# A change to a kernel

A Trainium2 kernel in raw Bass. Each change is traced through the code before it is run; then its result is given, and at the end why.

## The inputs

From the reference program:

~~~python
kernel_name = 'mk_conv_preact_d4_conv_nchw256_r4_29c0bb'
~~~

The reference program's inputs, by name, type and shape:

~~~text
x: float32 [16, 64, 16, 16]
L0_conv_od1_ca: float32 [16, 64]
L0_conv_od1_fs: float32 [64, 16]
L0_conv_od1_fc: float32 [64, 16]
L0_conv_od1_ff: float32 [64, 16]
L0_conv_od1_fw: float32 [64, 16]
L0_conv_od1_sp: float32 [1, 64, 3, 3]
L0_conv_od1_W: float32 [64, 64]
L0_conv_bn1_g: float32 [64]
L0_conv_bn1_b: float32 [64]
L0_conv_bn1_m: float32 [64]
L0_conv_bn1_v: float32 [64]
L0_conv_od2_ca: float32 [16, 64]
L0_conv_od2_fs: float32 [64, 16]
L0_conv_od2_fc: float32 [64, 16]
L0_conv_od2_ff: float32 [128, 16]
L0_conv_od2_fw: float32 [128, 16]
L0_conv_od2_sp: float32 [1, 64, 3, 3]
L0_conv_od2_W: float32 [128, 64]
L0_conv_bn2_g: float32 [128]
L0_conv_bn2_b: float32 [128]
L0_conv_bn2_m: float32 [128]
L0_conv_bn2_v: float32 [128]
L0_conv_proj_w: float32 [64, 128]
L0_conv_bn3_g: float32 [64]
L0_conv_bn3_b: float32 [64]
L0_conv_bn3_m: float32 [64]
L0_conv_bn3_v: float32 [64]
L0_conv_ca_w1: float32 [4, 64]
L0_conv_ca_w2: float32 [64, 4]
L0_conv_sa_w: float32 [1, 2, 7, 7]
L1_conv_Wk: float32 [64, 64]
L1_conv_bk: float32 [64]
L1_conv_Wq: float32 [64, 64]
L1_conv_bq: float32 [64]
L1_conv_Wv: float32 [64, 64]
L1_conv_bv: float32 [64]
L1_conv_Wr: float32 [64, 64]
L1_conv_br: float32 [64]
L1_conv_w_dw: float32 [64, 2]
L2_conv_W3: float32 [64, 64, 3, 3]
L2_conv_W1: float32 [64, 64]
L2_conv_b: float32 [64, 8]
L3_conv_w_qk: float32 [128, 64]
L3_conv_qk_g: float32 [128]
L3_conv_qk_b: float32 [128]
L3_conv_qk_m: float32 [128]
L3_conv_qk_v: float32 [128]
L3_conv_w_v: float32 [64, 64]
L3_conv_v_g: float32 [64]
L3_conv_v_b: float32 [64]
L3_conv_v_m: float32 [64]
L3_conv_v_v: float32 [64]
L3_conv_w_pe: float32 [64, 1, 5, 5]
L3_conv_pe_g: float32 [64]
L3_conv_pe_b: float32 [64]
L3_conv_pe_m: float32 [64]
L3_conv_pe_v: float32 [64]
L3_conv_w_proj: float32 [64, 64]
L3_conv_pr_g: float32 [64]
L3_conv_pr_b: float32 [64]
L3_conv_pr_m: float32 [64]
L3_conv_pr_v: float32 [64]
~~~

## The kernel

This version passes the check below. Parts that the changes do not touch are left out, as marked.

~~~python
from contextlib import ExitStack
import numpy as np
import concourse.bass as bass
from concourse import mybir
P = 128
C = 64
NB = 16
NP = NB // 2
W = 16
HW = W * W
CH = NP // 2
NG = NP // 2
GB = 2 * NG
NK = HW // P
# ... lines 15 to 19 left out
ROWS = (W + 2) * W
# ... lines 21 to 24 left out
WEIGHT = [("ca1", 128), ("gates1", 2 * 128), ("sp1", 18), ("W1", 128),
# ... lines 26 to 28 left out
          ("w1_row", 128),
          ("hetW", 9 * C),
          ("qW", 128), ("kW", 128), ("vW", 128), ("pW", 128)]
BN1, BN2, BN3, BNQ, BNK, BNV, BNPE, BNPR = range(8)
PE_HALF = 8
NBN = 10
PARAM = [("g", NBN), ("b", NBN), ("m", NBN), ("v", NBN), ("bk", 1), ("br", 1), ("bv", 1), ("w0", 1), ("hb", 8), ("pe", 25), ("pe4", 10)]
def places(table):
    at, out = 0, {}
    for name, n in table:
        out[name] = (at, at + n)
        at += n
    return out, at
PE_ROWS = 4
# ... lines 43 to 56 stand in the diff
    return jj if s == 0 else 2 + 2 * jj + s - 1
CHAIN = ([("norm", 0)] + [(n, 0) for n in ("ctx", "gate", "taps", "conv", "spread")] + [("y1",)]
         + [(n, 1) for n in ("ctx", "gate", "taps", "conv", "spread")]
         + [("y2", 0), ("y3", 0), ("y2", 1), ("y3", 1), ("mlp1",), ("mlp2",), ("h4T", 0), ("h4T", 1), ("conv7",),
            ("add", 0), ("add", 1)]
         + [("norm", 1), ("in1", 0), ("in1", 1), ("pyramid",), ("levels", 0), ("levels", 1), ("levels_T", 0),
            ("levels_T", 1), ("scores1", 0), ("scores1", 1), ("mix", 0), ("mix", 1), ("out1", 0), ("out1", 1)]
         + [("norm", 2), ("het", 0), ("het", 1)])
LAG = 3
def pos_step(j):
    return 4 if j + 1 < CH else 2
SCHEDULE = []
for n in range(len(CHAIN) + LAG):
    if n < len(CHAIN):
        SCHEDULE.append((*CHAIN[n], 0))
    if n == CHAIN.index(("ctx", 1)):
        SCHEDULE.append(("later_weights",))
    if n >= LAG:
        SCHEDULE.append((*CHAIN[n - LAG], 1))
TAIL = [("y2", 0, 1), ("mlp1", 0), ("mlp2", 0), ("y2", 1, 1), ("h4T", 0, 0), ("y3", 0, 1), ("h4T", 1, 0), ("y3", 1, 1), ("conv7", 0),
        ("mlp1", 1), ("mlp2", 1), ("add", 0, 0), ("add", 1, 0), ("h4T", 0, 1), ("h4T", 1, 1), ("norm", 1, 0), ("in1", 0, 0),
        ("conv7", 1), ("in1", 1, 0), ("add", 0, 1), ("add", 1, 1), ("pyramid", 0), ("norm", 1, 1)]
first, beyond = SCHEDULE.index(TAIL[0]), SCHEDULE.index(("levels", 0, 0))
assert sorted(SCHEDULE[first:beyond]) == sorted(TAIL)
# ... lines 81 to 87 stand in the diff
class ByGroup:
    def __init__(self, groups, axis):
        self.groups, self.axis = groups, axis
    def __getitem__(self, at):
        t = at[self.axis]
        g = (t.start if isinstance(t, slice) else t) // NG
        local = slice(t.start - NG * g, t.stop - NG * g) if isinstance(t, slice) else t - NG * g
        return self.groups[g][at[:self.axis] + (local,) + at[self.axis + 1:]]
def program(nc, x_in, const_in, weight_in, param_in, out):
# ... lines 97 to 99 left out
    X_AXIS = mybir.AxisListType.X
# ... lines 101 to 105 left out
    with ExitStack() as ctx:
        def sb(name, cols, dt=F32):
            return ctx.enter_context(nc.sbuf_tensor(name, [P, cols], dt))[:, :]
        def sem(name):
            return ctx.enter_context(nc.semaphore(name))
        psum = ctx.enter_context(nc.psum_tensor("psum", [P, 8 * 512], F32))
        def bank(n, a=0, b=512):
            return psum[:, n * 512 + a:n * 512 + b]
        X = sb("X", NP * HW).rearrange("p (t n) -> p t n", t=NP)
# ... lines 115 to 120 left out
        def wt(name):
            return weight[:, weight_at[name][0]:weight_at[name][1]]
# ... lines 123 to 125 left out
        K7 = wt("K7").rearrange("p (k c n) -> p k c n", k=NK, c=2)
        lap = [None, cst("lap1").rearrange("p (k n) -> p k n", k=NK), cst("lap2").rearrange("p (k n) -> p k n", k=NK)]
        hetW = wt("hetW").rearrange("p (x o) -> p x o", x=9)
# ... lines 129 to 137 left out
        bn_s, bn_t, bn_ve = sm(NBN), sm(NBN), sm(NBN)
# ... lines 139 to 154 left out
        pe_w, pe4_w = sm(25), sm(10)
        km_s, km_t = sm(HG), sm(HG)
        amax, abias, asum, arec = (sm(3 * NP).rearrange("p (t s) -> p t s", t=NP) for _ in range(4))
# ... lines 158 to 200 left out
        att = pairs(3 * C, "p (t s c) -> p t s c", s=3)
        ctxT = pairs(C)
        l1_end = used[0]
        mix, mix2 = e_l[0], e_l[1]
# ... lines 205 to 208 left out
        q3, k3 = (take(2 * 512).rearrange("p (s t m) -> p s t m", s=2, t=8) for _ in range(2))
        km = take(2 * 4 * 512).rearrange("p (s t h m) -> p s t h m", s=2, t=8, h=HG)
# ... lines 211 to 230 left out
        x_loaded = [sem(f"x_loaded{j}") for j in range(CH)]
# ... lines 232 to 245 left out
        S = {n: sem(n) for n in names}
# ... lines 247 to 269 left out
        where = {}
# ... lines 271 to 280 left out
        def _(pe):
# ... lines 282 to 285 left out
            def group_means(l, g, kind="small"):
                if l == 2 and g == 0:
                    kind = "bulk"
                n = claim(pe, ("gn", l, g), gn_coef[g], l + 1, kind)
                if l == 0 and g == 0:
                    pe.wait_ge(zeros_ready, 1)
                if g == 0:
                    keep_clock(n, (9, 4, 2, 0)[l])
                pe.wait_ge(gn_mv[g], NG * (l + 1))
                if l == 0:
                    pe.wait_ge(pairavg_loaded, 16)
                mm(bank(n, 0, 8), cst("pairavg"), mv[l][:, 4 * g:4 * g + 4, :].rearrange("p t s -> p (t s)"),
                   start=True, stop=True).then_inc(gn_avg[g], 1)
            conv_in = [(xn0, ctx1, xmean, "ca1", "gates1", 4), (h1, ctx2, hsum1, "ca2", "gates2", 6)]
            def context(i, g):
# ... lines 301 to 310 left out
            def gates(i, g):
# ... lines 312 to 323 left out
            def tap_sums(i, g):
# ... lines 325 to 337 left out
            def shift_taps(i, g):
# ... lines 339 to 428 left out
            def in1(jj, g):
                j = 2 * g + jj
                ts = (2 * j, 2 * j + 1)
# ... lines 432 to 435 left out
                for q, t in enumerate(ts):
# ... lines 437 to 441 left out
                mm(bank(n), wt("Wk"), xn1[:, 2 * j:2 * j + 2, :].rearrange("p t n -> p (t n)"),
                   start=True, stop=True).then_inc(k_mm, 1)
                for key, w, mm_sem, ready in (("qT", "Wq", qT_mm, ql_ready), ("vT", "Wv", vT_mm, vT_ready)):
                    n = claim(pe, (key, j), ready, j + 1)
                    for q, t in enumerate(ts):
                        for k in range(NK):
                            at = (q * NK + k) * 128
                            last = mm(bank(n, at, at + 128), xn1[:, t, k * 128:(k + 1) * 128], wt(w),
                                      start=True, stop=True)
                    last.then_inc(mm_sem, 1)
            def pyramid(g):
                pe.wait_ge(xT_ready, 2 * g + 2)
# ... lines 454 to 459 stand in the diff
                                      xT[:, k, 4 * g:4 * g + 4, :].rearrange("p t c -> p (t c)"),
                                      start=(k == 0), stop=(k == NK - 1))
                        last.then_inc(lT_mm, 1)
            def level_back(j, s):
                g = j // 2
                pe.wait_ge(lT_ready, (g * 2 + s) * NK)
                step = j * 2 + s - 1
                n = claim(pe, ("l", step), el_ready[g], 2 * level_step(j % 2, s) + 2)
# ... lines 468 to 472 left out
            def exp_T(j, s):
                g = j // 2
                step = level_step(j % 2, s)
                pe.wait_ge(el_ready[g], 2 * step + 2)
                n = claim(pe, ("elT", g, step), elT_ready[g], step + 1)
# ... lines 478 to 553 left out
            def out1(jj, g):
# ... lines 555 to 567 left out
            def het(jj, g, first, beyond):
                j = 2 * g + jj
                pe.wait_ge(xn_ready[g], 2 * NG + 2 * jj + 2)
                for tap in range(first, beyond):
                    dy, dx = divmod(tap, 3)
# ... lines 573 to 606 left out
            def block3_pos(j, dx):
# ... lines 608 to 611 left out
                for c in range(4):
                    last = mm(bank(n)[32 * c:32 * c + 32, :], w4[:, c % 2, dx, :],
                              v4[:, j % 2, c, :].rearrange("p (t y x) -> p t y x", t=2, y=20)[:, :, 0:W, dx:dx + W], start=(dx == 0), stop=(dx + 1 == columns(j)),
                              tile_position=(0, 32 * c))
                if dx + 1 == columns(j):
                    last.then_inc(pe_mm, 1)
            def scores3(t):
                j = t // 2
                if t % 2 == 0:
                    pe.wait_ge(q3_ready, j + 1)
                    pe.wait_ge(km_ready, HG * (j + 1))
                banks = [claim(pe, ("s", 4 * t + r), ssub_ready, 4 * t + r + 1, "S") for r in range(4)]
                for a2 in range(2):
                    for c in range(2):
                        a = 4 * (t % 2) + 2 * a2 + c
                        for r in range(4):
                            rows = slice(32 * r, 32 * r + 32)
                            last = mm(bank(banks[r], a2 * 256, a2 * 256 + 256)[64 * c:64 * c + 64, :],
                                      q3[rows, j % 2, a, :], km[rows, j % 2, a, :, :].rearrange("p h m -> p (h m)"),
# ... lines 631 to 662 left out
                    last = tr(bank(n, a2 * 128, a2 * 128 + 128), ob[:, t % 2, a2, :], ident)
                last.then_inc(oT_mm, 1)
            def out3(t, kind="M"):
                pe.wait_ge(opp_ready, t + 1)
                n = claim(pe, ("y3out", t), yout_ready, t + 1, kind)
                mm(bank(n, 0, HW), wt("pW"), opp[:, t % 2, :], start=True, stop=True).then_inc(y3out_mm, 1)
# ... lines 669 to 675 stand in the diff
                     "het": het, "start3": start3}
            for name, *at in SCHEDULE:
                if name in steps:
                    steps[name](*at)
            scores3(0)
            het(1, 1, 6, 9)
# ... lines 682 to 684 left out
            for w in range(NT):
# ... lines 686 to 691 left out
                if w == 2:
                    group_means(3, 1, "M")
# ... lines 694 to 699 left out
                if 1 <= j < CH - 1 and r8 == 2:
                    keys_values3(j + 1, "pos")
                if j + 1 < CH and r8 == 4:
                    queries3(j + 1)
                if r8 == 6 and j + 1 < CH:
# ... lines 705 to 720 left out
        def _(dve):
# ... lines 722 to 724 left out
            def step(ins):
                small_n[0] += 1
                ins.then_inc(dve_small, 1)
                dve.wait_ge(dve_small, small_n[0])
            def mark(ins):
                small_n[0] += 1
                ins.then_inc(dve_small, 1)
                return small_n[0]
            def gn_stats(l, t, src_sem, value):
                dve.wait_ge(src_sem, value)
                v.bn_stats(stats[l][:, t, :], X[:, t, :]).then_inc(dve_small, 1)
                small_n[0] += 1
                stats_at[(l, t)] = small_n[0]
            def gn_aggr(l, g, pair=None):
                ts = range(4 * g, 4 * g + 4) if pair is None else range(4 * g + 2 * pair, 4 * g + 2 * pair + 2)
                for t in ts:
                    dve.wait_ge(dve_small, stats_at[(l, t)])
                    v.bn_aggr(mv[l][:, t, :], stats[l][:, t, :]).then_inc(gn_mv[g], 1)
            def gn_variance(l, g):
# ... lines 744 to 750 left out
                v.scalar_tensor_tensor(out=gn_ve[l][:, c], in0=gn_d2[l][:, c], scalar=GN_EPS, in1=avg[:, :, 1],
                                       op0=ALU.add, op1=ALU.add).then_inc(gn_var[g], 1)
            def gn_coefs(l, g):
# ... lines 754 to 757 left out
                v.scalar_tensor_tensor(out=gn_nb[l][:, c], in0=avg[:, :, 0], scalar=-1.0, in1=gn_rs[l][:, c],
                                       op0=ALU.mult, op1=ALU.mult).then_inc(gn_coef[g], 1)
# ... lines 760 to 772 left out
            def norm(l, g):
                if l == 0:
# ... lines 775 to 777 left out
                    if g == 0:
                        dve.wait_ge(param_loaded, 16)
                        v.tensor_scalar(bn_ve, par("v"), 1e-5, None, ALU.add).then_inc(bn_ve_ready, 1)
# ... lines 781 to 783 left out
                    v.tensor_tensor(xmean[:, c], gn_d[0][:, c], gn_rs[0][:, c], ALU.mult).then_inc(xmean_ready, 1)
# ... lines 785 to 806 left out
            def context(i, g):
                dve.wait_ge(ctx_mm[i], g + 1)
                v.tensor_scalar((ctx1, ctx2)[i][:, NG * g:NG * (g + 1)], bank(where[("ctx", i, g)], 0, NG),
                                (1.0, 1.0 / HW)[i], 0.0, ALU.mult, ALU.max).then_inc(ctx_ready[i], 1)
            def gates(i, g):
                if i == 0 and g == 0:
# ... lines 813 to 815 left out
                    v.tensor_tensor(bn_t, par("b"), bn_t, ALU.subtract).then_inc(bn_ready, 1)
                    dve.wait_ge(bn_ready, 1)
                gate = (gate1, gate2)[i]
                c = slice(NG * g, NG * (g + 1))
                dve.wait_ge(gate_tanh[i], g + 1)
                v.tensor_scalar(gate[:, :, c], gate[:, :, c], 0.5, 0.5, ALU.mult, ALU.add).then_inc(gate_ready[i], 1)
# ... lines 822 to 835 left out
            def map_input(i, g):
                for j in (2 * g, 2 * g + 1):
                    c = slice(2 * j, 2 * j + 2)
                    dve.wait_ge(map_ready[i], 2 * j + 2)
                    if i == 0:
                        dve.wait_ge(y1_mm, j + 1)
                        v.scalar_tensor_tensor(out=xs0[:, c, :], in0=sp_map[0][:, c, :], scalar=1.0,
                                               in1=bank(where[("y1", j)]).rearrange("p (t n) -> p t n", t=2),
                                               op0=ALU.add, op1=ALU.mult).then_inc(xs_ready[0], 1)
                    else:
                        dve.wait_ge(h1_ready, 2 * j + 2)
                        v.scalar_tensor_tensor(out=hs1[:, c, :], in0=sp_map[1][:, c, :], scalar=1.0,
                                               in1=h1[:, c, W:W + HW], op0=ALU.add, op1=ALU.mult).then_inc(xs_ready[1], 1)
            def later_weights():
                dve.wait_ge(w_late, 16)
                dve.wait_ge(const_loaded, 16)
                v.tensor_tensor(w0br, par("w0"), par("br"), ALU.mult).then_inc(bias_ready, 1)
                for at, of in ((km_s, bn_s), (km_t, bn_t)):
                    v.tensor_scalar(at, cst("headmask"), of[:, BNK:BNK + 1], None, ALU.mult).then_inc(kms_ready, 1)
                v.tensor_reduce(hb_sum, par("hb"), X_AXIS, ALU.add).then_inc(bias_ready, 1)
                v.tensor_tensor(wr_s, wt("Wr"), wt("w0_row"), ALU.mult).then_inc(row_ready, 1)
# ... lines 857 to 861 left out
            def channel_mlp1(g):
                c = slice(NG * g, NG * (g + 1))
                dve.wait_ge(h3_ready, NG * (g + 1))
                v.tensor_scalar(pooled[:, 0, c], hsum3[:, c], 1.0 / HW, None, ALU.mult).then_inc(mean_ready, 1)
# ... lines 866 to 869 left out
                v.tensor_tensor(mlp_s[0:8, c], mlp_r[0:8, 0, c], mlp_r[0:8, 1, c], ALU.add).then_inc(mlp1_ready, 1)
            def channel_gate(g):
                dve.wait_ge(cag_tanh, g + 1)
                own = cag[:, NG * g:NG * (g + 1)]
                v.tensor_scalar(own, own, 0.5, 0.5, ALU.mult, ALU.add).then_inc(cag_ready, 1)
            def tokens4(jj, g):
                if g == 0:
                    dve.wait_ge(cag_ready, 1)
                    for t in (2 * jj, 2 * jj + 1):
                        v.tensor_scalar(h4[:, t, :], h3[:, t, :], cag[:, t:t + 1], None, ALU.mult).then_inc(h4_ready, 1)
# ... lines 880 to 892 left out
            def mean4(g):
                dve.wait_ge(sT_part, 4 * (g + 1))
                own_images = sT[:, 0, :, g, :, :].rearrange("p k q i -> p k (q i)")
                v.tensor_scalar(own_images, own_images, 1.0 / C, None, ALU.mult).then_inc(sT_ready, 1)
            def add0(jj, g):
# ... lines 898 to 901 left out
                gate = psum[:, at:at + 1024].rearrange("p (t n) -> p t n", t=2)[:, :, 0:HW]
                step(v.scalar_tensor_tensor(out=x_add[:, c, :], in0=gate, scalar=1.0, in1=h4[:, c, :],
                                            op0=ALU.add, op1=ALU.mult))
                v.scalar_tensor_tensor(out=X[:, c, :].rearrange("p t n -> p (t n)"),
                                       in0=x_add[:, c, :].rearrange("p t n -> p (t n)"), scalar=0.5,
                                       in1=X[:, c, :].rearrange("p t n -> p (t n)"), op0=ALU.mult, op1=ALU.add)\
# ... lines 908 to 912 left out
            def keys_max(j):
                dve.wait_ge(k_mm, j + 1)
                c = slice(2 * j, 2 * j + 2)
                step(v.tensor_reduce(kmax[:, c], bank(where[("k", j)]).rearrange("p (t n) -> p t n", t=2), X_AXIS, ALU.max))
                step(v.tensor_scalar(kmax[:, c], kmax[:, c], par("bk"), None, ALU.add))
                v.tensor_scalar(kbias[:, c], kmax[:, c], -1.0, par("bk"), ALU.mult, ALU.add).then_inc(kbias_ready, 1)
            def level_max(j, s):
# ... lines 920 to 927 left out
                step(v.tensor_reduce(lmax[s][:, c], src, X_AXIS, ALU.max))
                v.tensor_scalar(lbias[s][:, c], lmax[s][:, c], -1.0, None, ALU.mult).then_inc(lbias_ready[j // 2], 1)
            def tokens(j):
                c = slice(2 * j, 2 * j + 2)
                dve.wait_ge(qT_mm, j + 1)
                v.tensor_tensor(qT[:, c, :, :].rearrange("p t k c -> p (t k) c"),
                                bank(where[("qT", j)]).rearrange("p (t c) -> p t c", t=4),
                                wt("bq_row").unsqueeze(1).broadcast_to([P, 4, 128]), ALU.add).then_inc(ql_ready, 1)
            def q_view(j):
                return qT[:, 2 * j:2 * j + 2, :, :].rearrange("p t k (b c) -> p (t k b) c", b=2)
            def queries_sub(j):
                dve.wait_ge(ql_ready, j + 1)
                c = slice(8 * j, 8 * j + 8)
                v.tensor_reduce(qmax[:, c], q_view(j), X_AXIS, ALU.max).then_inc(qmax_ready, 1)
            def queries_norm(j):
                dve.wait_ge(qexp_ready, j + 1)
                c = slice(8 * j, 8 * j + 8)
                step(v.tensor_reduce(qsum[:, c], q_view(j), X_AXIS, ALU.add))
                v.reciprocal(qrec[:, c], qsum[:, c]).then_inc(qrec_ready, 1)
            def scores_in(t):
                dve.wait_ge(a_mm, t + 1)
                n = where[("a", t)]
                v.tensor_reduce(amax[:, t, :], bank(n, 0, 3 * C).rearrange("p (s c) -> p s c", s=3), X_AXIS, ALU.max)\
                    .then_inc(amax_ready, 1)
                v.tensor_copy(ctxT[:, t, :], bank(n, 3 * C, 4 * C)).then_inc(ctxT_ready, 1)
                step(v.reciprocal(lrec[:, t, :], lsum[:, t, :]))
                dve.wait_ge(amax_ready, t + 1)
                v.scalar_tensor_tensor(out=abias[:, t, :], in0=amax[:, t, :], scalar=-1.0, in1=lrec[:, t, :],
                                       op0=ALU.mult, op1=ALU.mult).then_inc(arec_ready, 1)
            def mixing(j):
                c = slice(2 * j, 2 * j + 2)
                ts = (2 * j, 2 * j + 1)
                dve.wait_ge(att_ready, 2 * j + 2)
# ... lines 961 to 982 stand in the diff
            def add_out1(t):
                dve.wait_ge(y1out_mm, t + 1)
                v.scalar_tensor_tensor(out=X[:, t, :], in0=bank(where[("y1out", t)], 0, HW), scalar=w0br,
                                       in1=X[:, t, :], op0=ALU.add, op1=ALU.add).then_inc(x_ready[1], 1)
                gn_stats(2, t, x_ready[1], t + 1)
# ... lines 988 to 1001 left out
            def mix1(jj, g):
                if jj == 0 and g == 0:
                    dve.wait_ge(bias_ready, 2)
                    dve.wait_ge(vb_mm, 1)
                    v.tensor_tensor(w0br, w0br, bank(where["vb"], 0, 1), ALU.add).then_inc(bias_ready, 1)
                mixing(2 * g + jj)
            def out1(jj, g):
# ... lines 1009 to 1018 left out
            def stats3_in_order(jj, g):
                if (jj, g) != (0, 1):
                    stats3(jj, g)
            def start3():
                first_keys()
                stats3(0, 1)
# ... lines 1025 to 1036 stand in the diff
                v.tensor_tensor(acc[:, s:s + 2, :].rearrange("p s n -> p (s n)"), bank(where[("pe", j)]),
                                low[:, 2 * j:2 * j + 2, :].rearrange("p t n -> p (t n)"), ALU.add).then_inc(acc_ready, 1)
            def column_tap(j, q, dy):
                t = 2 * j + q
                if dy == 0:
# ... lines 1042 to 1048 stand in the diff
            def softmax_max(w):
                dve.wait_ge(s_mm, w + 1)
                src = bank(where[("s", w)]).rearrange("p (h m) -> p h m", h=HEADS)
                v.tensor_reduce(smax[:, w, :], src, X_AXIS, ALU.max).then_inc(smax_ready, 1)
            def softmax_in(w):
                src = bank(where[("s", w)]).rearrange("p (h m) -> p h m", h=HEADS)
# ... lines 1055 to 1057 left out
                v.tensor_tensor(s_sub[:, w % NE, :].rearrange("p (h m) -> p h m", h=HEADS), src,
                                smax[:, w, :].unsqueeze(2).broadcast_to([P, HEADS, AP_]), ALU.subtract)\
                    .then_inc(ssub_ready, 1)
            def normalise(t):
# ... lines 1062 to 1064 left out
                src = bank(where[("o", t)], 0, AREA * 72).rearrange("p (g h e) -> p g h e", g=4, h=HEADS)
                v.reciprocal(orec[:, t, :, :], src[:, :, :, 8]).then_inc(orec_ready, 1)
                dve.wait_ge(orec_ready, t + 1)
                v.tensor_tensor(ob[:, t % 2, :, :].rearrange("p a (b h d) -> p (a b) h d", b=2, h=HEADS), src[:, :, :, 0:8],
                                orec[:, t, :, :].unsqueeze(3).broadcast_to([P, 4, HEADS, HD]), ALU.mult)\
                    .then_inc(ob_ready, 1)
# ... lines 1071 to 1077 stand in the diff
                    dve.wait_ge(y3out_mm, t - 1)
                v.scalar_tensor_tensor(out=opp[:, t % 2, :], in0=bank(where[("oT", t)], 0, HW), scalar=bn_t[:, BNPE:BNPE + 1],
                                       in1=acc[:, t % 4, :], op0=ALU.add, op1=ALU.add).then_inc(opp_ready, 1)
            def add_out3(t):
                dve.wait_ge(y3out_mm, t + 1)
                dve.wait_ge(xt_ready, t + 1)
                if t >= 4:
                    dve.wait_ge(stored[t % 4], 32 * (t // 4))
                v.scalar_tensor_tensor(out=yout[:, t % 4, :], in0=bank(where[("y3out", t)], 0, HW),
                                       scalar=bn_s[:, BNPR:BNPR + 1], in1=X[:, t, :], op0=ALU.mult, op1=ALU.add)\
                    .then_inc(yout_ready, 1)
            steps = {"norm": norm, "ctx": context, "gate": gates, "spread": map_input,
                     "later_weights": later_weights, "y3": pool_max, "mlp1": channel_mlp1, "mlp2": channel_gate, "h4T": tokens4,
                     "conv7": conv7, "add": add0, "in1": in1, "levels": levels1, "scores1": scores1, "mix": mix1,
                     "out1": out1, "apply": apply2, "stats3": stats3_in_order, "start3": start3}
            for name, *at in SCHEDULE:
                if name in steps:
                    steps[name](*at)
            for w in range(NT):
# ... lines 1097 to 1107 left out
                if w >= 8:
                    for q, dy in column_steps(w // 8 - 1).get(w % 8, ()):
                        column_tap(w // 8 - 1, q, dy)
# ... lines 1111 to 1129 left out
        def _(act):
            a = nc.scalar
            a.dma_start(X[:, 2:4, :], x_dram[:, 2:4, :]).then_inc(x_loaded[1], 16)
            def fill_values():
                act.wait_ge(zeros_ready, 1)
                a.activation(table_cell, zeros[:, 0:1], ACT.Silu)
                for g in range(2):
                    cells = va_half[g].rearrange("p t b h e -> p (t b h e)")
                    a.activation(cells, zeros[:, 0:1].broadcast_to([P, VA_COLS]), ACT.Copy).then_inc(values_filled, 1)
                act.wait_ge(values_filled, 2)
                for hh in range(2):
                    half = slice(64 * hh, 64 * hh + 64)
                    for g in range(2):
                        ones = va_half[g][half].rearrange("p t b (g h) e -> p (t b g) h e", h=2)
                        a.activation(ones[:, :, hh, 8], zeros[half, :], ACT.Copy, bias=1.0).then_inc(values_filled, 1)
            fill_values()
            def gates(i, g):
# ... lines 1147 to 1156 left out
            def input_gate(i, g):
                for t in range(NG * g, NG * (g + 1)):
                    act.wait_ge(map_mm[i], t + 1)
                    a.activation(sp_map[i][:, t, :], bank(where[("map", i, t)], 0, HW), ACT.Tanh,
                                 scale=0.5).then_inc(map_ready[i], 1)
            def silu1(g):
                act.wait_ge(dyn_ready[0], 3 * (g + 1))
                for t in range(NG * g, NG * (g + 1)):
                    act.wait_ge(xs_ready[0], t // 2 + 1)
                    a.activation(h1[:, t, W:W + HW], xs0[:, t, :], ACT.Silu,
                                 scale=sa1[:, 0, t:t + 1], bias=bn_t[:, BN1:BN1 + 1], accum_out=hsum1[:, t:t + 1])\
                        .then_inc(h1_ready, 1)
            def silu2(jj, g):
                act.wait_ge(dyn_ready[1], 3 * (g + 1))
                for t in (4 * g + 2 * jj, 4 * g + 2 * jj + 1):
                    for b in range(2):
                        act.wait_ge(y2_mm, 2 * t + b + 1)
                        a.activation(h2[:, t, b, :], bank(where[("y2", t, b)], 0, HW), ACT.Silu,
                                     scale=sa2[:, b, t:t + 1], bias=bn_t[:, BN2:BN2 + 1]).then_inc(h2_ready, 1)
            def silu3(jj, g):
                for t in (4 * g + 2 * jj, 4 * g + 2 * jj + 1):
                    act.wait_ge(y3_mm, t + 1)
                    a.activation(h3[:, t, :], bank(where[("y3", t)], 0, HW), ACT.Silu, scale=bn_s[:, BN3:BN3 + 1],
                                 bias=bn_t[:, BN3:BN3 + 1], accum_out=hsum3[:, t:t + 1]).then_inc(h3_ready, 1)
# ... lines 1181 to 1191 left out
            def second_scaled(jj, g):
                if g == 1:
                    act.wait_ge(cag_ready, 2)
                    for t in (NG + 2 * jj, NG + 2 * jj + 1):
                        a.activation(h4[:, t, :], h3[:, t, :], ACT.Copy, scale=cag[:, t:t + 1]).then_inc(h4_ready, 1)
# ... lines 1197 to 1200 left out
            def exp_keys(j):
                act.wait_ge(kbias_ready, j + 1)
                for q in range(2):
                    t = 2 * j + q
                    a.activation(ek[:, t, :], bank(where[("k", j)], q * HW, (q + 1) * HW), ACT.Exp,
                                 bias=kbias[:, t:t + 1], accum_out=ksum[:, t:t + 1]).then_inc(ek_ready, 1)
            def copy_T(key, mm_sem, step, j, dst, ready):
                act.wait_ge(mm_sem, step + 1)
# ... lines 1209 to 1223 left out
            def pyramid_out(g):
                for s in (1, 2):
                    for jn in range(NK):
                        step = (g * 2 + s - 1) * NK + jn
                        act.wait_ge(lT_mm, step + 1)
# ... lines 1229 to 1238 left out
            def channel_softmax(t):
                act.wait_ge(arec_ready, t + 1)
                for s in range(3):
                    last = a.activation(att[:, t, s, :], bank(where[("a", t)], s * C, (s + 1) * C), ACT.Exp, scale=lrec[:, t, s:s + 1],
                                        bias=abias[:, t, s:s + 1], accum_out=asum[:, t, s:s + 1])
                last.then_inc(att_ready, 1)
            def levels_out(j, l):
                g, step = j // 2, level_step(j % 2, l)
# ... lines 1247 to 1270 left out
            def block3_q(j):
# ... lines 1272 to 1274 left out
                a.activation(q3[:, j % 2, :, :].rearrange("p t m -> p (t m)"), bank(where[("q3", j)]), ACT.Identity,
                             scale=bn_s[:, BNQ:BNQ + 1], bias=bn_t[:, BNQ:BNQ + 1]).then_inc(q3_ready, 1)
            def block3_k(j):
                act.wait_ge(kv3_mm, j + 1)
                a.activation(k3[:, j % 2, :, :].rearrange("p t m -> p (t m)"), bank(where[("k3", j)]), ACT.Identity,
                             scale=bn_s[:, BNK:BNK + 1], bias=bn_t[:, BNK:BNK + 1]).then_inc(k3_ready, 1)
            def block3_v(j):
                act.wait_ge(kv3_mm, j + 1)
                a.activation(v_pad[:, 2 * j:2 * j + 2, 2:18, 2:18],
                             bank(where[("v3", j)]).rearrange("p (t y x) -> p t y x", t=2, y=W), ACT.Identity,
                             scale=bn_s[:, BNV:BNV + 1], bias=bn_t[:, BNV:BNV + 1]).then_inc(v3_ready, 1)
# ... lines 1286 to 1296 left out
            def masked_keys(j, h):
# ... lines 1298 to 1300 left out
                a.activation(km[:, j % 2, :, h, :], k3[:, j % 2, :, :],
                             ACT.Copy, scale=cst("headmask")[:, h:h + 1]).then_inc(km_ready, 1)
            def exp3(u):
                act.wait_ge(ssub_ready, u + 1)
                if u >= NE:
                    act.wait_ge(e3T_mm, u - NE + 1)
                a.activation(e3[:, u % NE, :], s_sub[:, u % NE, :], ACT.Exp, scale=HD ** -0.5).then_inc(e3_ready, 1)
            def probs_out(u):
                act.wait_ge(e3T_mm, u + 1)
# ... lines 1310 to 1318 stand in the diff
            for name, *at in SCHEDULE:
                if name in steps:
                    steps[name](*at)
            for w in range(NT + 2):
                j, r8 = divmod(w, 8)
                if w >= 2:
                    probs_out(w - 2)
                if r8 == 6 and j + 1 < CH:
# ... lines 1327 to 1332 left out
                if j + 1 < CH:
# ... lines 1334 to 1347 left out
        def _(pool):
            g_ = nc.gpsimd
            g_.memset(half_neg, -0.5).then_inc(half_ready, 1)
            def zero_pads(i):
                for g in range(2):
                    ts = slice(NG * g, NG * (g + 1))
                    rows = (xn0, h1)[i][:, ts, :].rearrange("p t (y x) -> p t y x", x=W)
                    g_.memset(rows[:, :, 0:W + 2:W + 1, :], 0.0).then_inc(pad_ready, 1)
                    g_.memset(wsps[i][:, ts, :, 6:32], 0.0).then_inc(pad_ready, 1)
                    g_.memset(taps_x[i][g][:, :, 0:W + 2:W + 1], 0.0).then_inc(pad_ready, 1)
            def zero_borders():
                g_.memset(sT.rearrange("p c k g q i -> p (c k g q i)"), 0.0).then_inc(zero_ready, 1)
                g_.memset(xn_pad[:, :, 0:18:17, :], 0.0).then_inc(zero_ready, 1)
                g_.memset(xn_pad[:, :, 1:17, 0:18:17], 0.0).then_inc(zero_ready, 1)
                for a in (0, 18):
                    g_.memset(v_pad[:, :, a:a + 2, :], 0.0).then_inc(zero3_ready, 1)
                    g_.memset(v_pad[:, :, 2:18, a:a + 2], 0.0).then_inc(zero3_ready, 1)
            def gn_power(l, g):
                pool.wait_ge(gn_var[g], l + 1)
                c = slice(4 * g, 4 * g + 4)
                g_.tensor_tensor(gn_rs[l][:, c], gn_ve[l][:, c], half_neg[:, 0:4], ALU.pow).then_inc(gn_pow[g], 1)
# ... lines 1369 to 1374 left out
            g_.tensor_tensor(bn_ve, bn_ve, half_neg, ALU.pow).then_inc(bn_pow_ready, 1)
            gn_power(0, 1)
            pool.wait_ge(bn_ready, 1)
            g_.tensor_scalar(pe_w, par("pe"), bn_s[:, BNPE:BNPE + 1], None, ALU.mult).then_inc(diag_ready, 1)
            pool.wait_ge(diag_ready, 1)
            pool.wait_ge(const_loaded, 16)
            for h in range(2):
                c = slice(5 * h, 5 * h + 5)
                g_.tensor_scalar(pe4_w[:, c], par("pe4")[:, c], bn_s[:, PE_HALF + h:PE_HALF + h + 1], None, ALU.mult)\
                    .then_inc(pe4_ready, 1)
                pool.wait_ge(pe4_ready, h + 1)
                g_.tensor_tensor(w4[:, h, :, :], cst("eye4").unsqueeze(1).broadcast_to([P, 5, 32]),
                                 pe4_w[:, c].unsqueeze(2).broadcast_to([P, 5, 32]), ALU.mult).then_inc(diag_ready, 1)
            def q_view(j):
                return qT[:, 2 * j:2 * j + 2, :, :].rearrange("p t k (b c) -> p (t k b) c", b=2)
            def in1(jj, g):
                j = 2 * g + jj
                pool.wait_ge(qmax_ready, j + 1)
                g_.tensor_tensor(q_view(j), q_view(j), qmax[:, 8 * j:8 * j + 8].unsqueeze(2).broadcast_to([P, 8, C]), ALU.subtract)\
                    .then_inc(qsub_ready, 1)
            def levels1(jj, g):
                j = 2 * g + jj
                pool.wait_ge(qrec_ready, j + 1)
                g_.tensor_tensor(q_view(j), q_view(j), qrec[:, 8 * j:8 * j + 8].unsqueeze(2).broadcast_to([P, 8, C]), ALU.mult)\
                    .then_inc(qsm_ready, 1)
            steps = {"in1": in1, "levels": levels1}
            for name, *at in SCHEDULE:
                if name in steps:
                    steps[name](*at)
                elif name == "norm" and at[0]:
                    gn_power(*at)
# ... lines 1406 to 1412 stand in the diff
                    pool.wait_ge(va_mm, j)
                g_.tensor_copy(v_flat.rearrange("p t (y x) -> p t y x", y=W), v_pad[:, 2 * j:2 * j + 2, 2:18, 2:18])\
                    .then_inc(flat_ready, 1)
            def lower_taps(j, first, beyond):
# ... lines 1417 to 1431 stand in the diff
            gn_power(3, 1)
            for j in range(CH):
# ... lines 1434 to 1440 stand in the diff
        def _(sp):
            def load_x(j):
                sp.dma_start(X[:, 2 * j:2 * j + 2, :], x_dram[:, 2 * j:2 * j + 2, :]).then_inc(x_loaded[j], 16)
            load_x(0)
            head = const_at["pairavg"][1]
            sp.dma_start(const[:, 0:head], const_in[:, 0:head]).then_inc(pairavg_loaded, 16)
# ... lines 1447 to 1453 left out
            def shifted_values(j):
# ... lines 1455 to 1457 left out
                for c in range(4):
                    for s in range(PE_ROWS):
# ... lines 1460 to 1465 left out
            for t in range(NP):
                if t % 2 == 0 and t // 2 + 3 < CH:
# ... lines 1468 to 1479 left out
def pack(table, parts):
    at, n = places(table)
    out = np.zeros((P, n), np.float32)
# ... lines 1483 to 1487 left out
def constants():
    i = np.arange(P)
    same_group = (i[:, None] // 2 == i[None] // 2) * 0.5
    y, x = np.divmod(np.arange(HW), W)
    def blur(ksize, sigma):
# ... lines 1493 to 1497 left out
        dy, dx = y[:, None] - y[None] + r, x[:, None] - x[None] + r
# ... lines 1499 to 1511 left out
        for dx in range(3):
# ... lines 1513 to 1527 left out
def layout(i):
    def col(a):
        return np.tile(np.asarray(a).reshape(-1, 1), (P // np.asarray(a).size, 1))
    def row(a):
        return np.broadcast_to(np.tile(np.asarray(a), 2), (P, P))
# ... lines 1533 to 1555 left out
    het = i["L2_conv_W3"][order][:, order].reshape(C, C, 9).transpose(1, 2, 0)
    centre = np.where(np.arange(9)[:, None] == 4, i["L2_conv_W1"][order][:, order].T[:, None, :], 0.0)
    het = np.where(same, het, centre).reshape(C, 9 * C)
# ... lines 1559 to 1598 left out
~~~

## The check

Each version is built for the chip and then run in the instruction-level simulator with its race detector on. The run must end, and the outputs must be finite and agree with the reference within bounds. A version can fail by a data race, a semaphore race, a deadlock, NaN or inf, wrong values, a read of memory that it has not written, or a refusal by the build. The simulator fills memory that was never written with NaN and refuses most reads of bytes that still belong to an earlier tile.

## Change 1, to the kernel above

~~~diff
--- before.py
+++ after.py
@@ -43,14 +43,18 @@
 PADS = 6
 HG = 4
 QUADRANTS = [(b, p) for b in range(2) for p in range(2)]
-DVE_TAPS = [(dy, dx) for dy in range(PE_ROWS, 5) for dx in range(5)]
-ND = len(DVE_TAPS)
+COLUMN = 3
+LOWER_TAPS = [(dy, dx) for dy in range(PE_ROWS, 5) for dx in range(5)] + [(dy, 4) for dy in range(COLUMN, PE_ROWS)]
+def lower_count(j):
+    return len(LOWER_TAPS) if j + 1 < CH else 5
+def lower_base(j):
+    return sum(lower_count(i) for i in range(j))
 def columns(j):
     return 4 if j + 1 < CH else 5
 def column_steps(j):
     if j + 2 < CH:
-        return {2: [(0, 0)], 3: [(0, 1), (1, 0)], 4: [(0, 2)], 5: [(0, 3)], 7: [(1, 1), (1, 2), (1, 3)]}
-    return {2 + dy: [(0, dy), (1, dy)] for dy in range(4)}
+        return {2: [(0, 0)], 3: [(0, 1), (1, 0)], 4: [(0, 2)], 7: [(1, 1), (1, 2)]}
+    return {2 + dy: [(0, dy), (1, dy)] for dy in range(COLUMN)}
 def column_place(j, q, dy):
     return [tap for n in sorted(column_steps(j)) for tap in column_steps(j)[n]].index((q, dy))
 def level_step(jj, s):
@@ -81,7 +85,7 @@
 SCHEDULE[first:beyond] = TAIL
 del SCHEDULE[SCHEDULE.index(("mix", 0, 1)):]
 SCHEDULE += [("norm", 2, 0), ("het_x", 0, 0), ("het_x", 1, 0), ("mix", 0, 1), ("apply", 0), ("out1", 0, 1), ("mix", 1, 1),
-             ("het", 0, 0, 0, 7), ("out1", 1, 1), ("het", 0, 0, 7, 9), ("het", 1, 0, 0, 3), ("norm", 2, 1), ("apply", 1),
+             ("het", 0, 0, 0, 9), ("out1", 1, 1), ("het", 1, 0, 0, 3), ("norm", 2, 1), ("apply", 1),
              ("het", 1, 0, 3, 9), ("stats3", 0, 0),
              ("het_x", 0, 1), ("stats3", 1, 0), ("het", 0, 1, 0, 6), ("norm", 3, 0), ("het", 0, 1, 6, 9), ("het_x", 1, 1),
              ("stats3", 0, 1), ("het", 1, 1, 0, 3), ("start3",), ("het", 1, 1, 3, 6)]
@@ -454,6 +458,8 @@
                 for s in (1, 2):
                     for jn in range(NK):
                         step = (g * 2 + s - 1) * NK + jn
+                        if step == 3:
+                            group_means(1, 1)
                         n = claim(pe, ("lT", step), lT_ready, step + 1)
                         for k in range(NK):
                             last = mm(bank(n), lap[s][:, k, jn * 128:(jn + 1) * 128],
@@ -669,7 +675,10 @@
             def start3():
                 keys_values3(0, "v0")
                 queries3(0, "pos")
-            steps = {"norm": group_means, "ctx": context, "gate": gates, "taps": tap_sums, "conv": shift_taps,
+            def means(l, g):
+                if (l, g) != (1, 1):
+                    group_means(l, g)
+            steps = {"norm": means, "ctx": context, "gate": gates, "taps": tap_sums, "conv": shift_taps,
                      "y1": y1, "y2": y2, "y3": y3, "mlp1": channel_mlp1,
                      "mlp2": channel_mlp2, "h4T": tokens4, "conv7": conv7, "add": add0, "in1": in1, "pyramid": pyramid,
                      "levels": levels1, "levels_T": levels_T, "scores1": scores1, "mix": mix1, "out1": out1, "het_x": het_x,
@@ -961,22 +970,14 @@
                 recs = mark(v.reciprocal(arec[:, c, :], asum[:, c, :]))
                 krecs = mark(v.reciprocal(krec[:, c], ksum[:, c]))
                 dve.wait_ge(dve_small, recs)
-                at = {}
-                for t in ts:
-                    at[t] = mark(v.tensor_scalar(mix[:, t, 0:C], att[:, t, 0, :], arec[:, t, 0:1], None, ALU.mult))
-                for s in (1, 2):
-                    for t in ts:
-                        dve.wait_ge(dve_small, at[t])
-                        at[t] = mark(v.scalar_tensor_tensor(out=mix[:, t, 0:C], in0=att[:, t, s, :],
-                                                            scalar=arec[:, t, s:s + 1], in1=mix[:, t, 0:C],
-                                                            op0=ALU.mult, op1=ALU.add))
-                for t in ts:
-                    dve.wait_ge(dve_small, at[t])
-                    at[t] = mark(v.tensor_tensor(mix[:, t, 0:C], mix[:, t, 0:C], wt("w1_row")[:, 0:C], ALU.mult))
+                step(v.tensor_tensor(att[:, c, :, :], att[:, c, :, :], arec[:, c, :].unsqueeze(3).broadcast_to([P, 2, 3, C]), ALU.mult))
+                step(v.tensor_reduce(mix[:, c, 0:C], att[:, c, :, :].rearrange("p t s c -> p t c s"), X_AXIS, ALU.add))
+                scaled = mark(v.tensor_tensor(mix[:, c, 0:C], mix[:, c, 0:C],
+                                              wt("w1_row")[:, 0:C].unsqueeze(1).broadcast_to([P, 2, C]), ALU.mult))
                 dve.wait_ge(dve_small, krecs)
+                dve.wait_ge(dve_small, scaled)
                 for t in ts:
                     dve.wait_ge(cw_mm, t + 1)
-                    dve.wait_ge(dve_small, at[t])
                     v.scalar_tensor_tensor(out=mix2[:, t, 0:C], in0=bank(where[("cw", t)], 0, C),
                                            scalar=krec[:, t:t + 1], in1=mix[:, t, 0:C],
                                            op0=ALU.mult, op1=ALU.add).then_inc(mix_ready, 1)
@@ -1025,12 +1026,12 @@
             def first_keys():
                 dve.wait_ge(kms_ready, 2)
                 dve.wait_ge(kv3_mm, 1)
-                for h in range(HG):
+                for h in range(HG - 1):
                     v.tensor_scalar(km[:, 0, :, h, :], bank(where[("k3", 0)]).rearrange("p (t m) -> p t m", t=8),
                                     km_s[:, h:h + 1], km_t[:, h:h + 1], ALU.mult, ALU.add).then_inc(km_ready, 1)
             def positions(j):
                 dve.wait_ge(pe_mm, j + 1)
-                dve.wait_ge(low_ready, (ND - 1) * (j + 1))
+                dve.wait_ge(low_ready, lower_base(j + 1) - (j + 1))
                 if j >= 2:
                     dve.wait_ge(opp_ready, 2 * j - 2)
                 s = 2 * (j % 2)
@@ -1042,7 +1043,7 @@
                     dve.wait_ge(diag_ready, 1)
                     dve.wait_ge(acc_ready, j + 1)
                 else:
-                    dve.wait_ge(acc_step, 8 * j + column_place(j, q, dy - 1) + 1)
+                    dve.wait_ge(acc_step, 2 * COLUMN * j + column_place(j, q, dy - 1) + 1)
                 a = acc[:, t % 4, :].rearrange("p (y x) -> p y x", y=W)
                 v.scalar_tensor_tensor(out=a, in0=v_pad[:, t, dy:dy + W, 4:4 + W], scalar=pe_w[:, 5 * dy + 4:5 * dy + 5],
                                        in1=a, op0=ALU.mult, op1=ALU.add).then_inc(acc_step, 1)
@@ -1071,7 +1072,7 @@
             def add_pos(t):
                 dve.wait_ge(oT_mm, t + 1)
                 if t // 2 + 1 < CH:
-                    dve.wait_ge(acc_step, 8 * (t // 2) + column_place(t // 2, t % 2, 3) + 1)
+                    dve.wait_ge(acc_step, 2 * COLUMN * (t // 2) + column_place(t // 2, t % 2, COLUMN - 1) + 1)
                 else:
                     dve.wait_ge(acc_ready, CH)
                 if t >= 2:
@@ -1310,9 +1311,15 @@
                 if u >= NE:
                     act.wait_ge(o_mm, u - NE + 1)
                 a.activation(e3T[:, u % NE, :], bank(where[("e3T", u)]), ACT.Copy).then_inc(e3T_ready, 1)
+            def last_first_keys():
+                act.wait_ge(kms_ready, 2)
+                h = HG - 1
+                a.activation(km[:, 0, :, h, :], bank(where[("k3", 0)]).rearrange("p (t m) -> p t m", t=8), ACT.Identity,
+                             scale=km_s[:, h:h + 1], bias=km_t[:, h:h + 1]).then_inc(km_ready, 1)
             def start3():
                 block3_v(0)
                 block3_q(0)
+                last_first_keys()
             steps = {"gate": gates, "taps": taps_out, "conv": input_gate, "y1": silu1, "y2": silu2, "y3": silu3,
                      "mlp2": channel_gate, "h4T": second_scaled, "conv7": spatial_gate, "in1": in1, "pyramid": pyramid_out,
                      "levels": levels1, "levels_T": levels_T, "scores1": scores1, "stats3": het_out, "start3": start3}
@@ -1406,7 +1413,7 @@
             pool.wait_ge(diag_ready, 3)
             def shifted_input(t):
                 pool.wait_ge(xn_ready[t // NG], 3 * NG + t % NG + 1)
-                g_.tensor_scalar(X[:, t, :], X[:, t, :], bn_t[:, BNPR:BNPR + 1], None, ALU.add).then_inc(xt_ready, 1)
+                g_.tensor_tensor(X[:, t, :], X[:, t, :], bn_t[:, BNPR:BNPR + 1].broadcast_to([P, HW]), ALU.add).then_inc(xt_ready, 1)
             def values_flat(j):
                 pool.wait_ge(v3_ready, j + 1)
                 if j:
@@ -1417,15 +1424,17 @@
                 pair = slice(2 * j, 2 * j + 2)
                 total = low[:, pair, :].rearrange("p t (y x) -> p t y x", y=W)
                 for i in range(first, beyond):
-                    dy, dx = DVE_TAPS[i]
+                    dy, dx = LOWER_TAPS[i]
                     win = v_pad[:, pair, dy:dy + W, dx:dx + W]
                     part = low_part[:, i % 2, :, :].rearrange("p t (y x) -> p t y x", y=W)
-                    w_i = pe_w[:, 5 * PE_ROWS + i:5 * PE_ROWS + i + 1]
-                    g_.tensor_scalar(total if i == 0 else part, win, w_i, None, ALU.mult).then_inc(low_product, 1)
+                    if i == 1 and j:
+                        pool.wait_ge(low_ready, lower_base(j) - j)
+                    w_i = pe_w[:, 5 * dy + dx:5 * dy + dx + 1].unsqueeze(2).unsqueeze(3).broadcast_to([P, 2, W, W])
+                    g_.tensor_tensor(total if i == 0 else part, win, w_i, ALU.mult).then_inc(low_product, 1)
                     if i:
-                        pool.wait_ge(low_product, ND * j + i + 1)
+                        pool.wait_ge(low_product, lower_base(j) + i + 1)
                         if i > 1:
-                            pool.wait_ge(low_ready, (ND - 1) * j + i - 1)
+                            pool.wait_ge(low_ready, lower_base(j) - j + i - 1)
                         g_.tensor_tensor(total, total, part, ALU.add).then_inc(low_ready, 1)
             values_flat(0)
             lower_taps(0, 0, 2)
@@ -1434,7 +1443,7 @@
                 lower_taps(j, 2 if j == 0 else 0, 3)
                 if j + 1 < CH:
                     values_flat(j + 1)
-                lower_taps(j, 3, ND)
+                lower_taps(j, 3, lower_count(j))
                 shifted_input(2 * j)
                 shifted_input(2 * j + 1)
         @block.sync
~~~

### Trace

1. Hunks in order.
- Constants: `DVE_TAPS`/`ND` become `LOWER_TAPS`, `lower_count`, `lower_base`; `column_steps` drops dy 3.
- Schedule: `("het", 0, 0, 0, 9)` replaces the 0..7 and 7..9 pieces.
- PE: `group_means(1, 1)` moves into `pyramid` at step 3, and `means` skips it (`gn_mv`, `gn_coef`, a "small" bank).
- DVE `mixing`: batched over two images (`att`, `arec`, `mix`, `dve_small`).
- DVE `first_keys`: three heads instead of four (`km_ready`, bank k3). `positions`, `column_tap` and `add_pos` get new counts.
- ACT: new `last_first_keys` writes `km[:, 0, :, 3, :]`.
- Pool: `shifted_input` and `lower_taps` use `tensor_tensor` with broadcasts; new wait on `low_ready`; loop end `lower_count(j)`.

2. Tap coverage. CH = 4. `LOWER_TAPS` holds (4,0)..(4,4) and (3,4), six in all. For j = 0..2 the PE takes dx 0..3 of rows 0..3, DVE takes (0..2, 4), and Pool takes six. That is 16 + 3 + 6 = 25. For j = 3 `columns` is 5, so the PE takes 20 and Pool 5, again 25. The weight index `5 * dy + dx` gives 20..24 for row 4, as before, and 19 for (3,4). No tap is lost or doubled.

3. Pool counts. `lower_base` is 0, 6, 12, 18, 23. `positions` waits for `lower_base(j + 1) - (j + 1)`: 5, 10, 15, 19. Additions per pair are 5, 5, 5, 4, with sums 5, 10, 15, 19. Product waits for j = 1 run 6 + i + 1, so i = 5 waits 12, the twelfth product. For j = 3, i = 4 waits 23, the last. The add wait `lower_base(j) - j + i - 1` at j = 1, i = 2 is 6, the first addition of that pair. All agree.

4. Does `low_part` get overwritten too early with six taps? Tap i = 5 uses half 1, and the next pair's i = 1 writes half 1. The Trainium skill's GPSIMD page says consecutive Pool instructions do not form a barrier between cores, so a wait counts. It is there: `if i == 1 and j: pool.wait_ge(low_ready, lower_base(j) - j)`, which at j = 1 is 5, all additions of pair 0. Tap i = 2 writes half 0, last read by the addition of i = 4, covered by the same wait. Within a pair, i = 3 writes half 1 after i = 2 waited for addition 1, i = 4 follows the wait for addition 2, and i = 5 follows that for addition 3. Tap i = 0 writes `low[:, pair]`, fresh per pair.

5. Pool operands. `pe_w[:, k:k+1]` is [128,1]; two unsqueezes and a broadcast give [128,2,16,16], three free dims, equal to `win`. DVE's `normalise` already shows a `tensor_tensor` with three free dims. All operands are in SBUF, so Pool's lack of PSUM access does not bite. `pe_w` is guarded by `diag_ready`. The window of (3,4) is rows 3..18, columns 4..19, inside 20 x 20. Its border cells in columns 18..19 and row 18 belong to windows read before, (4,4) among them, apart from row 3, whose columns 18..19 come from the same right-hand memset. `shifted_input` adds a [128,256] broadcast of `bn_t`, the same sum as before.

6. Column taps. For j = 0 the order is (0,0), (0,1), (1,0), (0,2), (1,1), (1,2), six increments. Tap (0,2) waits 6j + 1 + 1 = 2; (1,1) waits 3; (1,2) waits 5. `add_pos` waits 4 for t = 0, 6 for t = 1, and at j = 2 (order (0,0),(1,0),(0,1),(1,1),(0,2),(1,2)) 12 + 5 = 17 and 18. Final taps sit at steps no later than the old dy 3 ones (4 against 5; 7 against 7; 4 against 5). So an `add_pos` issued after the old last tap still comes after the new one.

7. `group_means(1, 1)`. `pyramid(0)` has steps 0, 1, 2, 3, so the call is made once; `pyramid(1)` has 4..7. It waits `gn_mv[1] >= 8`. That needs DVE's additions ("add", 0, 1) and ("add", 1, 1), which stand before ("pyramid", 0) in `TAIL`, as do the ACT and PE parts they need. DVE has no "pyramid" entry, and its `norm` path needs `gn_avg[1]`, which now arrives earlier. Could ACT block it? ACT sits in `pyramid_out(0)` waiting for `lT_mm` 4, after its `conv7`. The additions need nothing later from it, so there is no cycle. The body of `claim` is left out; the kind "small" and the release `gn_coef[1]` at 2 are unchanged.

8. het 0..9 earlier. `het(0, 0)` waits only for `xn_ready[0]` 2*4+0+2 = 10 in the printed lines, already needed by tap 0. Nothing in out1(1,1) comes before those taps by any printed wait, so this only delays out1.

9. `mixing`, j = 0. After `att_ready` 2, `arec` is marked and `recs` waited. The product writes `att` [128,2,3,64] in place with `arec` broadcast, and `step` waits. The reduction views `p t c s` as [128,2,64,3], reduces s, and writes [128,2,64]; `step` waits. The scaling carries `scaled`, waited before `mix2` reads `mix`. `krecs` is waited too. The sum over s of att times arec, times w1_row, equals the old chain up to rounding. Slices pass through `ByGroup`: for j = 3, slice(6, 8) gives g = 1, local 2..4. Old code wrote both images behind the same entry wait, so the pair write claims no byte sooner. Whether `mix` has a narrow dtype that a reduction check refuses is not printed; `take` shows no dtype argument.

10. `last_first_keys`. It waits `kms_ready` 2, and `block3_v(0)` earlier in the same queue waits `kv3_mm` 1, so the bank is written. Identity with per-partition scale and bias gives k * km_s + km_t, as on DVE; shapes are [128,8,64] on both sides. `scores3` waits `km_ready >= 4`, which needs all three DVE increments and the ACT one, in any order. Can a `masked_keys(1, h)` increment stand in for a DVE one? ACT's `exp3` waits `ssub_ready`, produced by DVE after `first_keys`; the exact place among left-out lines is unseen. `scores3(0)` precedes the main loop on the PE.

11. Can ACT's place behind `block3_q(0)` deadlock the key bank? `queries3(0, "pos")` is issued before `scores3(0)` and names its own kind, while v takes "v0". The k kind and its release semaphore are left out. The printed order shows no cycle.

12. DVE heads 0..2 and ACT head 3 both read `bank(where[("k3", 0)])`, and no wait orders those reads. The Trainium skill's PSUM page says that ScalarE and VectorE reading one bank and quadrant at once collide on the chip, reads included. As byte accesses both are reads, which make no ordering race. On timing, ACT first runs two activations of 512 columns, while DVE runs three operations of 512 from PSUM. Overlap is possible, not certain. This stays the one real exposure.

13. Weighing. Counts, taps, buffer reuse and operand shapes all close. The riskiest new access is the shared read of bank k3. Its data is closed by `block3_v(0)`'s `act.wait_ge(kv3_mm, j + 1)` and its release by the total of four on `km_ready`, but simultaneous reading is not closed. A conflict there would be the first failure; a pass is more likely, since neither side writes the bank.

Verdict before the run: it passes the check (chance of passing: 73 in 100).

### Result

The version failed with a data race.

~~~text
PsumBankConflict: PSUM bank conflict (core 0): Activation READ(psum) and the earlier DVE READ(psum) both use PSUM bank 5, partitions 0-31, and nothing orders them: the earlier instruction is DVE instruction #322 and engine Activation is only synchronized with DVE instructions through #317.
Prior Instruction I-2668 : DVE TensorScalarPtr out=[dt.float32@region_set+4224:[[33300, 128], [256, 8], [1, 64]]] in=[dt.float32@psum_set+2560:[[4096, 128], [1, 512]], dt.float32@small_set+840:[[1200, 128], [1, 1]], dt.float32@small_set+844:[[1200, 128], [1, 1]]] op0=AluOpType.mult reverse0=False op1=AluOpType.add reverse1=False apply_transpose=False is_tensor_scalar_addr=False is_scalar_tensor_tensor=False is_tensor_tensor_scan=False negate_second_output=False  update:S[km_ready]++1
Current Instruction I-3335 : ACT Activation wait:S[kms_ready]>=2 out=[dt.float32@region_set+4288:[[33300, 128], [256, 8], [1, 64]]] in=[dt.float32@psum_set+2560:[[4096, 128], [1, 512]], dt.float32@small_set+845:[[1200, 128], [1, 1]], dt.float32@small_set+841:[[1200, 128], [1, 1]], 0] func=ActivationFunctionType.Identity  update:S[km_ready]++1
~~~

## Trying a fix

Step 12 of the trace found this fault: the earlier read, DVE #322, is a `first_keys` head, and the current one is `last_first_keys` on ACT, both in PSUM bank 5. ACT's `kms_ready` wait orders no head read. Waiting for the three DVE increments of `km_ready` supplies the order.

~~~diff
--- before.py
+++ after.py
@@ -1315,4 +1315,5 @@
                 act.wait_ge(kms_ready, 2)
                 h = HG - 1
+                act.wait_ge(km_ready, h)
                 a.activation(km[:, 0, :, h, :], bank(where[("k3", 0)]).rearrange("p (t m) -> p t m", t=8), ACT.Identity,
                              scale=km_s[:, h:h + 1], bias=km_t[:, h:h + 1]).then_inc(km_ready, 1)
~~~

`km_ready` reaches 3 only through the DVE heads, since ACT's own increments follow the wait in its queue. All DVE reads of bank 5 for these keys then precede ACT's. `first_keys` waits only for `kms_ready` and `kv3_mm`, so no cycle shows. The total stays four for `scores3`. The remaining risk is a second fault in the main loop, where the new tap counts run beside lines left out; the counts close on paper, so a pass is likely. Chance of passing: 86 in 100.

The patched version passed the check.

The run confirms that the wait for three `km_ready` increments orders ACT's read after DVE's three and that no second fault was behind it; the patched version was not run on a chip. The patch cures the fault. It gives up the overlap of ACT's head with the three DVE heads, but keeps the split. The printed lines show no second such place to mend.

## Why change 1 failed

The Trainium skill's PSUM page decides the case: accesses by two engines to one bank and quadrant need an order, even when both only read. Before the change, `first_keys` took all heads on DVE, so one engine alone, in the printed lines, read that bank for pair 0. On a chip, reads that overlap raise `PSUM_COLLISION`, and the readers mostly get wrong data; whether they overlap in time here was not run.

The trace in hindsight. Step 12 found the pair and the missing order and called it "the one real exposure", but discounted it: "As byte accesses both are reads, which make no ordering race." That holds for bytes, but it does not settle the check, which also compares accesses by bank; the page cited in the same step counts reads against reads.

Its timing remark, "Overlap is possible, not certain", did not help either. A detector of unordered accesses needs no actual overlap, only the absence of an order, which the step had already stated. Step 13 rested its forecast of a pass on "neither side writes the bank", which is true but does not order two reads. It also named four `km_ready` increments as the bank's release, although step 11 had noted that the release semaphore is left out.

Step 10 checked that the bank was written before ACT's read, but did not ask which other engine reads it. It also noted that `km_ready` takes the DVE and ACT increments "in any order", which is enough for `scores3` but not for the two readers. The patched version has ACT wait on that same semaphore before its own increment. The recounted tap and semaphore numbers in steps 2, 3 and 6 hold.

To carry over. When part of the work on a PSUM bank is moved to another engine, look for a wait that orders the two engines' accesses to that bank and quadrant, reads against reads included. Waits on the matmul that filled the bank order the data, not the two readers.
